# A change to a kernel

A Trainium2 kernel in raw Bass. Each change is traced through the code before it is run; then its result is given, and at the end why.

## The inputs

From the reference program:

~~~python
kernel_name = 'mk_audio_tower_d1_tok_audfeat768_r4_ad7947'
~~~

The reference program's inputs, by name, type and shape:

~~~text
x: float32 [32, 375, 192]
L0_tok_gamma: float32 [192]
L0_tok_beta: float32 [192]
L0_tok_w: float32 [192]
L0_tok_b: float32 [1]
L0_attn_w_qkv: float32 [192, 576]
L0_attn_b_qkv: float32 [576]
L0_attn_w_l: float32 [12, 12]
L0_attn_b_l: float32 [12]
L0_attn_w_w: float32 [12, 12]
L0_attn_b_w: float32 [12]
L0_attn_w_proj: float32 [192, 192]
L0_attn_b_proj: float32 [192]
L0_ffn_router_w: float32 [8, 192]
L0_ffn_Wg: float32 [8, 768, 192]
L0_ffn_Wu: float32 [8, 768, 192]
L0_ffn_Wd: float32 [8, 192, 768]
~~~

## The kernel

This version passes the check below. Parts that the changes do not touch are left out, as marked.

~~~python
import concourse.bass as bass
# ... lines 2 to 7 stand in the diff
ACT = mybir.ActivationFunctionType
AX = mybir.AxisListType
B, N, C = 32, 375, 192
KEEP = int(N * 0.7)
H, D = 12, 16
E, F = 8, 768
EPS = 1e-5
SCALE = D ** -0.5
TPP = 3
NP = N // TPP
# ... lines 18 to 20 left out
TILE = 88
SIZES = [TILE, TILE, KEEP - 2 * TILE]
CH = C // 2
# ... lines 24 to 30 stand in the diff
    return (KEEP * (h + 1) - 1) // 128
def last_head(r):
    return (128 * r + rows_of(r) - 1) // KEEP
def before(r, ring):
# ... lines 35 to 40 stand in the diff
REGION = -(-T // 128) * 128
TILES = (2 * T + E * 127) // 128
TILES += TILES % 2
SLOTS = -(-(E * REGION + (TILES + 2) * 128) // 128 ** 2) * 128 ** 2
HF = F // 2
COLS = B * 3
def build(nc, x, gamma, beta, tok_w, tok_b, w_qkv, b_qkv, w_l, b_l, w_w, b_w, w_proj, b_proj,
          router_wT, WgT, WuT, WdT, out, xs, who, n_rows):
    outer = ExitStack()
    with outer:
        outer.enter_context(nc.allow_non_contiguous_dma(reason="biases and slot numbers"))
        def sem(name):
            return outer.enter_context(nc.semaphore(name))
        def alloc(ctx, name, shape, dt=F32):
            return ctx.enter_context(nc.sbuf_tensor(name, shape, dt))
        def sb(name, shape, dt=F32):
            return alloc(outer, name, shape, dt)
        bank = [outer.enter_context(nc.psum_tensor(f"bank{i}", [128, 512], F32)) for i in range(8)]
        ident = sb("ident", [128, 128])
        ones = sb("ones", [128, 128])
        upper = sb("upper", [TILE, TILE])
        iota8 = sb("iota8", [TILE, 3, E])
        valid = sb("valid", [TILE, 3, E])
# ... lines 64 to 69 stand in the diff
        gw = alloc(sel, "gw", [NP, C])
        gtmp = alloc(sel, "gtmp", [NP, 2, C])
# ... lines 72 to 86 left out
        x_out = alloc(sel, "x_out", [NP, 2, TPP, XW])
        above = alloc(sel, "above", [NP, 2, TPP])
# ... lines 89 to 124 stand in the diff
        n2T = alloc(att, "n2T", [CH, 2, KEEP])
        st2 = alloc(att, "st2", [TILE, 3, 6])
# ... lines 127 to 138 left out
        ed1 = alloc(att, "ed1", [TILE, 3])
        pos = alloc(att, "pos", [TILE, 3, E])
# ... lines 141 to 150 stand in the diff
        wu = alloc(ffn, "wu", [CH, 2 * E * F])
        wd = alloc(ffn, "wd", [128, E * (F // 128) * C])
# ... lines 153 to 182 left out
        scattered = [sem(f"scattered{i}") for i in range(2)]
        dve_rank = sem("dve_rank")
        w_loaded, ww_loaded = sem("w_loaded"), sem("ww_loaded")
        bl_loaded = sem("bl_loaded")
        prep_ready = sem("prep_ready")
        x_in_loaded, x_in_used = sem("x_in_loaded"), sem("x_in_used")
        x_res_loaded, x_res_ready = sem("x_res_loaded"), sem("x_res_ready")
# ... lines 190 to 206 stand in the diff
        att_over = sem("att_over")
# ... lines 208 to 231 left out
            def link(self, ins):
                self.mark(ins)
                self.sync()
            def end(self):
                assert self.n == self.per, (self.n, self.per)
        def wait_apart(eng, signal, value, passed):
            eng.wait_ge(signal, value)
            eng.sem_inc(passed, 1)
# ... lines 240 to 254 stand in the diff
            sp.sem_inc(n_stored, 32)
            xv = x.rearrange("b (p t) c -> p b t c", t=TPP)
# ... lines 257 to 282 stand in the diff
            def load_x(b):
                sp.dma_start(x_in[:, 0:2, :], xs[bass.ds(b * N, 2 * TILE), :].rearrange("(t p) w -> p t w", p=TILE)).then_inc(x_in_loaded, 16)
                sp.dma_start(x_in[0:SIZES[2], 2, :], xs[bass.ds(b * N + 2 * TILE, SIZES[2]), :]).then_inc(x_in_loaded, 16)
            def load_res(b):
                sp.dma_start(x_res[:, 0:2, :], xs[bass.ds(b * N, 2 * TILE), 0:C].rearrange("(t p) w -> p t w", p=TILE)).then_inc(x_res_loaded, 16)
                sp.dma_start(x_res[0:SIZES[2], 2, :], xs[bass.ds(b * N + 2 * TILE, SIZES[2]), 0:C]).then_inc(x_res_loaded, 16)
            def store(b):
                sp.wait_ge(hres_ready, b + 1)
                sp.dma_start(out[bass.ds(b * KEEP, 2 * TILE), :].rearrange("(t p) w -> p t w", p=TILE), hres[:, 0:2, :]).then_inc(h_stored, 16)
                sp.dma_start(out[tok_rows(b, 2), :], hres[0:SIZES[2], 2, :]).then_inc(h_stored, 16)
# ... lines 293 to 307 stand in the diff
            sp.dma_start(wg[:], WgT.rearrange("p k n -> p (k n)")).then_inc(fw_loaded, 16)
            sp.dma_start(wu[:], WuT.rearrange("p k n -> p (k n)")).then_inc(fw_loaded, 16)
            sp.dma_start(wd[:], WdT).then_inc(fw_loaded, 16)
            sp.wait_ge(tab_ready, 1)
            sp.wait_ge(ids_sent, 16 * 6 * B)
            def load_who(i, s, n):
                at = sp.value_load(tile_at[0:1, bass.ds(i, 1)], min_val=0, max_val=SLOTS - 128)
# ... lines 315 to 324 left out
        def _(pool):
# ... lines 326 to 332 left out
            ch.link(pool.iota(iota8[:], pattern=[[0, 3], [1, E]], base=0, channel_multiplier=0,
                              allow_small_or_imprecise_dtypes=True))
            ch.link(pool.memset(valid[:], 1.0))
            ch.link(pool.affine_select(out=valid[:], in_=valid[:], compare_op=ALU.is_gt, fill=0.0, base=KEEP,
                                       pattern=[[-TILE, 3], [0, E]], channel_multiplier=-1))
            ch.link(pool.iota(run[:], pattern=[[REGION, E]], base=0, channel_multiplier=0,
                              allow_small_or_imprecise_dtypes=True))
            ch.link(pool.memset(earlier[:], 1.0))
            for t in range(TPP):
                ch.link(pool.affine_select(out=earlier[:, t, :].rearrange("p (a q) -> p a q", a=TPP),
                                           in_=earlier[:, t, :].rearrange("p (a q) -> p a q", a=TPP),
                                           compare_op=ALU.is_gt, fill=0.0, base=t,
                                           pattern=[[-1, TPP], [-TPP, NP]], channel_multiplier=TPP))
# ... lines 346 to 351 stand in the diff
                for s in range(2):
                    pool.wait_ge(place_ready, 2 * i + s + 1)
                    wait_apart(pool, xout_ready, 2 * i + s + 1, pool_passed)
                    for t in range(TPP):
                        pool.indirect_dma_start(out=xs, out_offset=bass.IndirectOffsetOnAxis(ap=place[:, s, t:t + 1], axis=0),
# ... lines 357 to 382 stand in the diff
                    n = SIZES[t]
                    ins = pool.tensor_tensor(x_res[0:n, t, :], x_res[0:n, t, :], bp[0:n, :], ALU.add)
                ins.then_inc(x_res_ready, 1)
            def inv_std(b):
                pool.wait_ge(ve_ready, b + 1)
                pool.tensor_tensor(ra[:], ve[:], half[:], ALU.pow).then_inc(pow_ready, 1)
            def send_ids(b):
                wait_apart(pool, slots_ready, b + 1, pool_passed)
                for t in range(3):
                    n = SIZES[t]
# ... lines 393 to 417 stand in the diff
            ch.link(pool.iota(tix[:], pattern=[[1, TILES + 2]], base=0, channel_multiplier=0,
                              allow_small_or_imprecise_dtypes=True))
            ch.link(pool.iota(base8[:], pattern=[[REGION, E]], base=0, channel_multiplier=0,
                              allow_small_or_imprecise_dtypes=True))
# ... lines 422 to 457 left out
        def _(act):
# ... lines 459 to 461 left out
            def spread(i, first=False):
                for s in range(2):
                    b = 2 * i + s
                    act.wait_ge(rows_ready, b + 1)
                    src = score[:, bass.ds(b * TPP, TPP)].unsqueeze(2).to_broadcast([NP, TPP, NP])
                    nc.scalar.activation(sc_wide[:, s], src, ACT.Copy).then_inc(wide_ready, 1)
                    if not first:
                        act.wait_ge(scattered[s], 16 * TPP * i)
                    nc.scalar.activation(x_out[:, s].rearrange("p t w -> p (t w)"), xe[:, bass.ds(b * TPP * XW, TPP * XW)],
                                         ACT.Copy).then_inc(xout_ready, 1)
# ... lines 472 to 478 stand in the diff
                    ins = nc.scalar.activation(hnT[:, j, :], bank[6 + j][0:CH, 0:KEEP], ACT.Copy)
                ins.then_inc(hnT_ready, 1)
            def n2T_out(b):
                act.wait_ge(n2T_psum, b + 1)
                for j in range(2):
                    ins = nc.scalar.activation(n2T[:, j, :], bank[6 + j][0:CH, 0:KEEP], ACT.Copy)
                ins.then_inc(n2T_ready, 1)
            def q_head(b, g):
                for j in range(2):
                    ins = nc.scalar.activation(qh[:, j, g * KEEP:(g + 1) * KEEP], qs[:, j, :], ACT.Copy,
                                               scale=wl[:, j, g:g + 1])
                ins.then_inc(qh_ready, 1)
            def exp_out(b, r):
# ... lines 492 to 532 stand in the diff
            def gate(i, k):
                act.wait_ge(gu_psum, 2 * i + k + 1)
                wait(act, hh_ready, 2 * i + k - 1)
                nc.scalar.activation(sg[:, k * HF:(k + 1) * HF], bank[2 * k][:, 0:HF], ACT.Silu).then_inc(silu_done, 1)
# ... lines 537 to 555 left out
        def _(pe):
            pe.sem_inc(rows_ready, 2)
            pe.wait_ge(consts_ready, 1)
            with pe.Fori(0, B // 2) as i:
                for s in range(2):
# ... lines 561 to 563 left out
                    for t in range(TPP):
                        ins = pe.transpose(bank[s][0:NP, t * NP:(t + 1) * NP], sc_wide[:, s, t, :], ident[0:NP, 0:NP])
# ... lines 566 to 571 stand in the diff
                        ins = pe.transpose(bank[6 + j][0:CH, TILE * t:TILE * t + n], hn[0:n, t, j * CH:(j + 1) * CH], ident[0:n, 0:n])
                ins.then_inc(hnT_psum, 1)
            def qk_in(b, which, signal):
                for c in range(2):
                    for k in range(2):
                        ins = pe.matmul(bank[6 + c][0:CH, 0:KEEP], wq[:, k, which * C + c * CH:which * C + (c + 1) * CH], hnT[:, k, :],
                                        start=(k == 0), stop=(k == 1))
                ins.then_inc(signal, 1)
            def v_in(b):
                for t in range(3):
                    n = SIZES[t]
                    dst = bank[6 + t // 2][0:n, (t % 2) * C:(t % 2) * C + C]
                    for k in range(2):
                        ins = pe.matmul(dst, hnT[:, k, TILE * t:TILE * t + n], wq[:, k, 2 * C:3 * C], start=(k == 0), stop=(k == 1))
# ... lines 586 to 596 stand in the diff
                if r == 0:
                    pe.wait_ge(kT_ready, b + 1)
# ... lines 599 to 627 stand in the diff
                    for k in range(2):
                        ins = pe.matmul(dst, oT[:, k, TILE * t:TILE * t + n], wp[:, k, :], start=(k == 0), stop=(k == 1))
                ins.then_inc(proj_psum, 1)
            def n2T_in(b):
                pe.wait_ge(n2_ready, b + 1)
                for j in range(2):
                    for t in range(3):
                        n = SIZES[t]
                        ins = pe.transpose(bank[6 + j][0:CH, TILE * t:TILE * t + n], n2[0:n, t, j * CH:(j + 1) * CH], ident[0:n, 0:n])
                ins.then_inc(n2T_psum, 1)
            def route_in(b):
                pe.wait_ge(n2T_ready, b + 1)
                for t in range(3):
                    n = SIZES[t]
                    for k in range(2):
                        ins = pe.matmul(bank[6][0:n, E * t:E * t + E], n2T[:, k, TILE * t:TILE * t + n], rw[:, k, :], start=(k == 0), stop=(k == 1))
                ins.then_inc(router_psum, 1)
            def pos_in(b):
# ... lines 646 to 701 stand in the diff
            pe.wait_ge(tab_ready, 1)
# ... lines 703 to 748 left out
            h_turn(TILES - 1, 1)
            down(TILES - 1, expert(TILES - 1))
        @block.vector
        def _(dve):
            dve.sem_inc(rows_used, 2)
            ch = Chain(dve, dve_prep, 0)
            dve.wait_ge(tokp_loaded, 64)
            ch.link(dve.scalar_tensor_tensor(out=junk[:, 0, 0:C], in0=gtmp[:, 1], scalar=1.0, in1=gw[:], op0=ALU.mult, op1=ALU.mult, accum_out=c1[:]))
# ... lines 757 to 795 left out
            with dve.Fori(0, B // 2) as i:
                for s in range(2):
# ... lines 798 to 807 left out
                    dve.sem_inc(rows_used, 1)
                    dve.wait_ge(xout_ready, b + 1)
                    rk.link(dve.scalar_tensor_tensor(out=place[:, s], in0=above[:, s], scalar=row0[:, bass.ds(b, 1)], in1=equal[:, s],
                                                     op0=ALU.add, op1=ALU.add))
# ... lines 812 to 820 stand in the diff
                for t in range(3):
                    n = SIZES[t]
                    ins = dve.tensor_scalar(hn[0:n, t, :], x_in[0:n, t, 0:C], x_in[0:n, t, C:C + 1], x_in[0:n, t, C + 1:C + 2],
                                            ALU.subtract, ALU.mult)
                ins.then_inc(hn_ready, 1)
                dve.wait_ge(hn_ready, b + 1)
                dve.sem_inc(x_in_used, 1)
            def q_out(b):
                dve.wait_ge(q_psum, b + 1)
                wait(dve, qh_ready, b * H)
                for c in range(2):
                    ins = dve.tensor_scalar(qs[:, c, :], bank[6 + c][0:CH, 0:KEEP], bqk[:, c:c + 1], SCALE, ALU.add, ALU.mult)
                ins.then_inc(qs_ready, 1)
# ... lines 834 to 855 stand in the diff
                dve.tensor_reduce(nmax[0:n, r:r + 1], bank[r % 2][0:n, 0:KEEP], AX.X, ALU.max, negate=True).then_inc(max_done, 1)
            def row_bias(b, r):
                n = rows_of(r)
                dve.wait_ge(max_done, b * RT + r + 1)
                dve.tensor_scalar(nbias[0:n, r:r + 1], nmax[0:n, r:r + 1], bl[0:n, r:r + 1], bl[0:n, r:r + 1],
                                  ALU.subtract, ALU.add).then_inc(bias_ready, 1)
            def row_recip(b, r):
                n = rows_of(r)
                dve.wait_ge(exp_done, b * RT + r + 1)
                dve.reciprocal(rz[0:n, r:r + 1], zsum[0:n, r:r + 1]).then_inc(rz_done, 1)
# ... lines 866 to 884 stand in the diff
            def hres_out(b):
                c = post_c
                c.start(b)
                dve.wait_ge(proj_psum, b + 1)
# ... lines 889 to 944 left out
            def slot_out(b):
# ... lines 946 to 952 left out
                dve.sem_inc(pos_used, 1)
                c.link(dve.tensor_tensor(posm[:], oh[:], pos[:].unsqueeze(1).to_broadcast([TILE, 2, 3, E]), ALU.mult))
                c.link(dve.tensor_reduce(slots[:].rearrange("p t k -> p k t"), posm[:], AX.X, ALU.add))
                dve.tensor_copy(slot_u[:], slots[:].rearrange("p t k -> p k t"))
# ... lines 957 to 1014 stand in the diff
            L(dve.tensor_scalar(cnti[:], cnt[:], 127.0, None, ALU.add))
# ... lines 1016 to 1080 left out
    ins = [nc.dram_tensor(name, a.shape, mybir.dt.from_np(a.dtype), kind="ExternalInput").ap() for name, a in arrays.items()]
# ... lines 1082 to 1088 left out
~~~

## The check

Each version is built for the chip and then run in the instruction-level simulator with its race detector on. The run must end, and the outputs must be finite and agree with the reference within bounds. A version can fail by a data race, a semaphore race, a deadlock, NaN or inf, wrong values, a read of memory that it has not written, or a refusal by the build. The simulator fills memory that was never written with NaN and refuses most reads of bytes that still belong to an earlier tile.

## Change 1, to the kernel above

~~~diff
--- before.py
+++ after.py
@@ -2,6 +2,7 @@
 from concourse import mybir
 from contextlib import ExitStack
 F32 = mybir.dt.float32
+F32R = mybir.dt.float32r
 U32 = mybir.dt.uint32
 I32 = mybir.dt.int32
 ALU = mybir.AluOpType
@@ -24,7 +25,9 @@
 ROWS = H * KEEP
 RT = -(-ROWS // 128)
 P_RING = 4
-LAG = 3
+CA = 128
+CB = C - CA
+LAG_T, LAG_LO, LAG_AV, LAG_ACC = 2, 3, 4, 5
 def rows_of(r):
     return min(128, ROWS - 128 * r)
 def last_tile(h):
@@ -35,6 +38,9 @@
     if r >= ring:
         return r - ring + 1
     return max(q for q in range(RT) if q % ring == r % ring) + 1 - RT
+HEAD_PARTS = [(h, 0, h * D) for h in range(CA // D)] + \
+    [(h, 1, h * D - CA + twice) for h in range(CA // D, H) for twice in (0, CB)]
+W_LOADS = 8 + H + 2 * len(HEAD_PARTS)
 BL_PARTS = [(g, r, max(g * KEEP - 128 * r, 0), min((g + 1) * KEEP - 128 * r, 128))
             for g in range(H) for r in range(g * KEEP // 128, last_tile(g) + 1)]
 T = B * KEEP
@@ -64,6 +70,21 @@
         run = sb("run", [TILE, E])
         tile_e = sb("tile_e", [1, TILES + 2], I32)
         tile_at = sb("tile_at", [1, TILES + 2], I32)
+        att = ExitStack()
+        wq = alloc(att, "wq", [CH, 2, 3 * C])
+        bqk = alloc(att, "bqk", [CH, 4])
+        bv = alloc(att, "bv", [TILE, C])
+        wl = alloc(att, "wl", [CH, 2, H])
+        bl = alloc(att, "bl", [128, RT])
+        ww = alloc(att, "ww", [128, 2, H])
+        bw = alloc(att, "bw", [128, 2])
+        wp = alloc(att, "wp", [128, 2, C])
+        bp = alloc(att, "bp", [TILE, C])
+        rw = alloc(att, "rw", [CH, 2, E])
+        half = alloc(att, "half", [TILE, 3])
+        nobody = alloc(att, "nobody", [128, SLOTS // 128, 2], U32)
+        blank = alloc(att, "blank", [128, C])
+        idc = alloc(att, "idc", [TILE, 3])
         sel = ExitStack()
         xe = alloc(sel, "xe", [NP, B * TPP * XW])
         xe4 = xe[:].rearrange("p (b t w) -> p b t w", b=B, t=TPP)
@@ -89,36 +110,23 @@
         equal = alloc(sel, "equal", [NP, 2, TPP])
         place = alloc(sel, "place", [NP, 2, TPP], U32)
         sel.close()
-        att = ExitStack()
-        wq = alloc(att, "wq", [CH, 2, 3 * C])
-        bqk = alloc(att, "bqk", [CH, 4])
-        bv = alloc(att, "bv", [TILE, C])
-        wl = alloc(att, "wl", [CH, 2, H])
-        bl = alloc(att, "bl", [128, RT])
-        ww = alloc(att, "ww", [TILE, H, H, D])
-        wwt = alloc(att, "wwt", [TILE, H * H])
-        bw = alloc(att, "bw", [CH, 2])
-        wp = alloc(att, "wp", [CH, 2, C])
-        bp = alloc(att, "bp", [TILE, C])
-        rw = alloc(att, "rw", [CH, 2, E])
-        half = alloc(att, "half", [TILE, 3])
         x_in = alloc(att, "x_in", [TILE, 3, XW])
         hn = alloc(att, "hn", [TILE, 3, C])
         hnT = alloc(att, "hnT", [CH, 2, KEEP])
         qs = alloc(att, "qs", [CH, 2, KEEP])
-        kT = alloc(att, "kT", [CH, 2, KEEP])
+        kT = alloc(att, "kT", [CH, 2 * 2 * KEEP])
         v = alloc(att, "v", [TILE, 3, C])
-        vb_next = alloc(att, "vb_next", [CH, 2])
-        vb = alloc(att, "vb", [CH, 2])
+        vb = alloc(att, "vb", [128, 2])
         qh = alloc(att, "qh", [CH, 2, ROWS])
-        vh = alloc(att, "vh", [TILE, H, 3, C])
+        vs = alloc(att, "vs", [TILE, 3, 2 * CA + 4 * CB], F32R)
         nmax = alloc(att, "nmax", [128, RT])
         nbias = alloc(att, "nbias", [128, RT])
         zsum = alloc(att, "zsum", [128, RT])
         rz = alloc(att, "rz", [128, RT])
-        prob = alloc(att, "prob", [128, P_RING, KEEP])
-        pT = alloc(att, "pT", [TILE, 3, ROWS])
-        oT = alloc(att, "oT", [CH, 2, KEEP])
+        prob = alloc(att, "prob", [128, P_RING, 3 * TILE])
+        p_hi = alloc(att, "p_hi", [TILE, 3, ROWS], F32R)
+        p_lo = alloc(att, "p_lo", [TILE, 3, ROWS], F32R)
+        oT = alloc(att, "oT", [128, 2, KEEP])
         x_res = alloc(att, "x_res", [TILE, 3, C])
         hres = alloc(att, "hres", [TILE, 3, C])
         n2 = alloc(att, "n2", [TILE, 3, C])
@@ -141,10 +149,7 @@
         posm = alloc(att, "posm", [TILE, 2, 3, E])
         slots = alloc(att, "slots", [TILE, 3, 2])
         slot_u = alloc(att, "slot_u", [TILE, 2, 3], U32)
-        idc = alloc(att, "idc", [TILE, 3])
         who_out = alloc(att, "who_out", [TILE, 2, 3, 2], U32)
-        nobody = alloc(att, "nobody", [128, SLOTS // 128, 2], U32)
-        blank = alloc(att, "blank", [128, C])
         att.close()
         ffn = ExitStack()
         wg = alloc(ffn, "wg", [CH, 2 * E * F])
@@ -190,17 +195,19 @@
         hn_ready, hnT_psum, hnT_ready = sem("hn_ready"), sem("hnT_psum"), sem("hnT_ready")
         q_psum, qs_ready, k_psum, kT_ready = sem("q_psum"), sem("qs_ready"), sem("k_psum"), sem("kT_ready")
         v_psum, v_ready, vb_psum, vb_ready = sem("v_psum"), sem("v_ready"), sem("vb_psum"), sem("vb_ready")
-        vb_kept = sem("vb_kept")
-        qh_ready, vh_ready = sem("qh_ready"), sem("vh_ready")
+        vhi_ready, vlo_ready = sem("vhi_ready"), sem("vlo_ready")
+        qh_ready = sem("qh_ready")
         s_psum, max_done, bias_ready = sem("s_psum"), sem("max_done"), sem("bias_ready")
         exp_done, rz_done, prob_ready = sem("exp_done"), sem("rz_done"), sem("prob_ready")
-        t_psum, pT_ready, av_done, oT_ready = sem("t_psum"), sem("pT_ready"), sem("av_done"), sem("oT_ready")
+        t_psum, p_hi_ready, p_lo_ready = sem("t_psum"), sem("p_hi_ready"), sem("p_lo_ready")
+        u_psum, acc_done = sem("u_psum"), sem("acc_done")
         proj_psum, hres_ready, n2_ready = sem("proj_psum"), sem("hres_ready"), sem("n2_ready")
         ve_ready, pow_ready = sem("ve_ready"), sem("pow_ready")
         n2T_psum, n2T_ready, router_psum, lg_ready = sem("n2T_psum"), sem("n2T_ready"), sem("router_psum"), sem("lg_ready")
         oh_ready, pos_psum, pos_used = sem("oh_ready"), sem("pos_psum"), sem("pos_used")
         dl_ready, ed_ready = sem("dl_ready"), sem("ed_ready")
         slots_ready, ids_sent = sem("slots_ready"), sem("ids_sent")
+        blank_ready = sem("blank_ready")
         ids_zeroed, ids_free = sem("ids_zeroed"), sem("ids_free")
         dve_post, dve_route, dve_slot = sem("dve_post"), sem("dve_route"), sem("dve_slot")
         h_stored, n_stored = sem("h_stored"), sem("n_stored")
@@ -240,15 +247,22 @@
         def wait(eng, signal, value):
             if not isinstance(value, int) or value > 0:
                 eng.wait_ge(signal, value)
-        def batches(eng, body, edge):
-            body(0, False, True)
+        def batches(eng, body):
+            body(0, False, True, True)
             with eng.Fori(1, B - 1) as b:
-                body(b, True, True)
-            body(B - 1, True, False)
-            edge()
+                body(b, True, True, True)
+            body(B - 1, True, True, False)
+            body(B, True, False, False)
         def tok_rows(b, t):
             return bass.ds(b * KEEP + TILE * t, SIZES[t])
-        PROJ, N2T, ROUTE, POS, HNT, QQ, VV, VB = 2, 7, 10, 13, 15, 17, 18, 20
+        PROJ, N2T, ROUTE, POS = 7, 14, 16, 19
+        HN, HNT, QQ, KK, VV, VB = 0, 2, 4, 5, 9, 11
+        def lagging(b, r, lag, prev, this):
+            if r >= lag:
+                return [(b, r - lag)] if this else []
+            return [(b - 1, r - lag + RT)] if prev else []
+        def lagging_heads(b, r, lag, prev, this):
+            return [(bb, h) for bb, q in lagging(b, r, lag, prev, this) for h in range(H) if last_tile(h) == q]
         @block.sync
         def _(sp):
             sp.sem_inc(h_stored, 32)
@@ -257,26 +271,23 @@
             for g in range(GROUPS):
                 for b in range(g * BG, g * BG + BG):
                     sp.dma_start(xe4[:, b, :, 0:C], xv[:, b]).then_inc(x_loaded[g], 16)
-            for s in range(2):
-                sp.wait_ge(scattered[s], 16 * TPP * (B // 2))
+            half_rows = w_proj[CA:C, :]
             for dst, src in ((wq[:], w_qkv.rearrange("(j p) n -> p j n", p=CH)),
-                             (wp[:], w_proj.rearrange("(j p) n -> p j n", p=CH)),
+                             (wp[:, 0, :], w_proj[0:CA, :]), (wp[0:CB, 1, :], half_rows), (wp[CB:CA, 1, :], half_rows),
                              (rw[:], router_wT.rearrange("(j p) n -> p j n", p=CH)),
                              (bqk[:], b_qkv[0:2 * C].rearrange("(j p) -> p j", p=CH)),
                              (bv[:], b_qkv[2 * C:3 * C].partition_broadcast(TILE)),
-                             (bp[:], b_proj.partition_broadcast(TILE)),
-                             (wwt[:], w_w.rearrange("a b -> (a b)").partition_broadcast(TILE)),
-                             ):
+                             (bp[:], b_proj.partition_broadcast(TILE))):
                 sp.dma_start(dst, src).then_inc(w_loaded, 16)
-            heads = CH // D
-            for j in range(2):
-                for g in range(heads):
-                    hd = j * heads + g
-                    sp.dma_start(wl[g * D:(g + 1) * D, j, :], w_l[hd].partition_broadcast(D)).then_inc(w_loaded, 16)
-                    sp.dma_start(bw[g * D:(g + 1) * D, j:j + 1], b_w[hd:hd + 1].partition_broadcast(D)).then_inc(w_loaded, 16)
+            for hd in range(H):
+                p, j = hd * D % CH, hd * D // CH
+                sp.dma_start(wl[p:p + D, j, :], w_l[hd].partition_broadcast(D)).then_inc(w_loaded, 16)
+            for hd, j, p in HEAD_PARTS:
+                sp.dma_start(ww[p:p + D, j, :], w_w[:, hd].partition_broadcast(D)).then_inc(w_loaded, 16)
+                sp.dma_start(bw[p:p + D, j:j + 1], b_w[hd:hd + 1].partition_broadcast(D)).then_inc(w_loaded, 16)
             for g, r, lo, hi in BL_PARTS:
                 sp.dma_start(bl[lo:hi, r:r + 1], b_l[g:g + 1].partition_broadcast(hi - lo)).then_inc(bl_loaded, 16)
-            wait(sp, prep_ready, 1)
+            sp.wait_ge(blank_ready, 1)
             sp.dma_start(who.rearrange("(p n) o -> p n o", p=128), nobody[:]).then_inc(ids_zeroed, 16)
             sp.dma_start(n_rows[T:T + 128, :], blank[:]).then_inc(ids_zeroed, 16)
             sp.dma_start(out[T:T + 128, :], blank[:]).then_inc(ids_zeroed, 16)
@@ -293,15 +304,18 @@
                 sp.wait_ge(n2_ready, b + 1)
                 sp.dma_start(n_rows[bass.ds(b * KEEP, 2 * TILE), :].rearrange("(t p) w -> p t w", p=TILE), n2[:, 0:2, :]).then_inc(n_stored, 16)
                 sp.dma_start(n_rows[tok_rows(b, 2), :], n2[0:SIZES[2], 2, :]).then_inc(n_stored, 16)
+            for s in range(2):
+                sp.wait_ge(scattered[s], 16 * TPP * (B // 2))
             load_x(0)
-            def body(b, post, pre):
-                if pre:
+            def body(b, prev, this, nxt):
+                if nxt:
                     sp.wait_ge(x_in_used, b + 1)
                     load_x(b + 1)
-                if post:
+                if prev:
                     store(b - 1)
-                load_res(b)
-            batches(sp, body, lambda: store(B - 1))
+                if this:
+                    load_res(b)
+            batches(sp, body)
             sp.wait_ge(att_over, 4)
             sp.wait_ge(n_stored, 32 * B + 32)
             sp.wait_ge(h_stored, 32 * B + 32)
@@ -346,6 +360,13 @@
             ch.link(pool.iota(row0[:], pattern=[[N, B]], base=0, channel_multiplier=0,
                               allow_small_or_imprecise_dtypes=True))
             pool.sem_inc(consts_ready, 1)
+            ch.link(pool.memset(half[:], -0.5))
+            ch.link(pool.iota(nobody[:, :, 0].rearrange("p (a q) -> p a q", q=128), pattern=[[0, SLOTS // 128 // 128], [1, 128]], base=T, channel_multiplier=0))
+            ch.link(pool.memset(nobody[:, :, 1], 0))
+            ch.link(pool.memset(blank[:], 0.0))
+            ch.link(pool.iota(idc[:], pattern=[[TILE, 3]], base=0, channel_multiplier=1,
+                              allow_small_or_imprecise_dtypes=True))
+            pool.sem_inc(blank_ready, 1)
             for dst, src in ((gtmp[:, 0], gamma), (gtmp[:, 1], beta), (gw[:], tok_w), (tb[:], tok_b)):
                 pool.dma_start(dst, src.partition_broadcast(NP)).then_inc(tokp_loaded, 16)
             with pool.Fori(0, B // 2) as i:
@@ -357,26 +378,19 @@
                                                 in_=x_out[:, s, t, :], in_offset=None).then_inc(scattered[s], 16)
             for s in range(2):
                 pool.wait_ge(scattered[s], 16 * TPP * (B // 2))
-            ch.link(pool.memset(half[:], -0.5))
-            ch.link(pool.iota(nobody[:, :, 0].rearrange("p (a q) -> p a q", q=128), pattern=[[0, SLOTS // 128 // 128], [1, 128]], base=T, channel_multiplier=0))
-            ch.link(pool.memset(nobody[:, :, 1], 0))
-            ch.link(pool.memset(blank[:], 0.0))
             ch.link(pool.memset(hres[:], 0.0))
             ch.link(pool.memset(n2[:], 0.0))
             ch.link(pool.memset(lg[:], 0.0))
-            ch.link(pool.iota(idc[:], pattern=[[TILE, 3]], base=0, channel_multiplier=1,
-                              allow_small_or_imprecise_dtypes=True))
+            ch.link(pool.memset(v[:], 0.0))
+            ch.link(pool.memset(vb[:], 0.0))
+            ch.link(pool.memset(vs[:].bitcast(F32), 0.0))
+            ch.link(pool.memset(prob[:], 0.0))
             pool.sem_inc(prep_ready, 1)
-            def v_heads(b, done_before):
-                pool.wait_ge(v_ready, b + 1)
-                for h in range(H):
-                    if done_before:
-                        pool.wait_ge(av_done, (b - 1) * H + h + 1)
-                    for t in range(3):
-                        n = SIZES[t]
-                        ins = pool.tensor_tensor(vh[0:n, h, t, :], v[0:n, t, :],
-                                                 ww[0:n, h].rearrange("p g d -> p (g d)"), ALU.mult)
-                    ins.then_inc(vh_ready, 1)
+            def v_lo(b):
+                pool.wait_ge(vhi_ready, b + 1)
+                pool.tensor_tensor(vs[:, :, CA:2 * CA], v[:, :, 0:CA], vs[:, :, 0:CA].bitcast(F32), ALU.subtract)
+                pool.tensor_tensor(vs[:, :, 2 * CA + CB:2 * CA + 2 * CB], v[:, :, CA:C],
+                                   vs[:, :, 2 * CA:2 * CA + CB].bitcast(F32), ALU.subtract).then_inc(vlo_ready, 1)
             def residual(b):
                 pool.wait_ge(x_res_loaded, 32 * b + 32)
                 for t in range(3):
@@ -393,25 +407,20 @@
                     for k in range(2):
                         pool.indirect_dma_start(out=who, out_offset=bass.IndirectOffsetOnAxis(ap=slot_u[0:n, k, t:t + 1], axis=0),
                                                 in_=who_out[0:n, k, t, :], in_offset=None).then_inc(ids_sent, 16)
-            def body(b, post, pre):
-                if post:
+            def body(b, prev, this, nxt):
+                if this:
+                    v_lo(b)
+                if prev:
                     inv_std(b - 1)
+                if this:
+                    residual(b)
+                if prev:
                     send_ids(b - 1)
-                if b is not None:
-                    residual(b)
-                if post:
                     pool.wait_ge(ids_sent, 16 * 6 * b)
                     pool.sem_inc(ids_free, 1)
-                if pre:
-                    v_heads(b + 1, True)
-            wait(pool, prep_ready, 2)
             pool.wait_ge(ids_zeroed, 48)
             pool.sem_inc(ids_free, 1)
-            v_heads(0, False)
-            def edge():
-                inv_std(B - 1)
-                send_ids(B - 1)
-            batches(pool, body, edge)
+            batches(pool, body)
             pool.wait_ge(ids_sent, 16 * 6 * B)
             pool.sem_inc(att_over, 1)
             pool.wait_ge(att_over, 4)
@@ -472,7 +481,7 @@
             spread(0, True)
             with act.Fori(1, B // 2) as i:
                 spread(i)
-            wait(act, prep_ready, 2)
+            act.wait_ge(prep_ready, 1)
             def hnT_out(b):
                 act.wait_ge(hnT_psum, b + 1)
                 for j in range(2):
@@ -492,41 +501,51 @@
                 n = rows_of(r)
                 act.wait_ge(bias_ready, b * RT + r + 1)
                 wait(act, t_psum, b * RT + before(r, P_RING))
-                nc.scalar.activation(prob[0:n, r % P_RING, :], bank[r % 2][0:n, 0:KEEP], ACT.Exp,
+                nc.scalar.activation(prob[0:n, r % P_RING, 0:KEEP], bank[r % 2][0:n, 0:KEEP], ACT.Exp,
                                      bias=nbias[0:n, r:r + 1], accum_out=zsum[0:n, r:r + 1]).then_inc(exp_done, 1)
+            def p_hi_out(b, r):
+                n = rows_of(r)
+                act.wait_ge(t_psum, b * RT + r + 1)
+                nc.scalar.activation(p_hi[:, :, 128 * r:128 * r + n],
+                                     bank[2 + r % 2][0:TILE, 0:384].rearrange("p (t q) -> p t q", t=3)[:, :, 0:n],
+                                     ACT.Copy).then_inc(p_hi_ready, 1)
+            def v_hi(b):
+                act.wait_ge(v_ready, b + 1)
+                wait(act, u_psum, b * 2 * H)
+                nc.scalar.activation(vs[:, :, 0:CA], v[:, :, 0:CA], ACT.Copy)
+                nc.scalar.activation(vs[:, :, 2 * CA:2 * CA + CB], v[:, :, CA:C], ACT.Copy)
+                nc.scalar.activation(vs[:, :, 2 * CA + 2 * CB:2 * CA + 3 * CB], v[:, :, CA:C], ACT.Copy).then_inc(vhi_ready, 1)
             def soft2(b):
                 act.wait_ge(dl_ready, b + 1)
                 nc.scalar.activation(ed[:], dl[:], ACT.Exp).then_inc(ed_ready, 1)
-            def body(b, post, pre):
+            def body(b, prev, this, nxt):
                 for r in range(RT):
-                    exp_out(b, r)
-                    if post and r == N2T + 1:
+                    if this:
+                        exp_out(b, r)
+                    for bb, q in lagging(b, r, LAG_T, prev, this):
+                        p_hi_out(bb, q)
+                    if this and r == LAG_ACC:
+                        v_hi(b)
+                    if nxt and r == HNT:
+                        hnT_out(b + 1)
+                    if prev and r == N2T:
                         n2T_out(b - 1)
-                    if post and r == ROUTE + 1:
+                    if prev and r == ROUTE + 1:
                         soft2(b - 1)
-                    if pre and r == HNT + 1:
-                        hnT_out(b + 1)
-                    if pre and r == QQ + 2:
-                        act.wait_ge(qs_ready, b + 2)
-                    if pre and r >= QQ + 2:
-                        for g in (2 * (r - QQ - 2), 2 * (r - QQ - 2) + 1):
-                            if g < H and last_tile(g) <= r - 1:
-                                act.wait_ge(s_psum, b * RT + last_tile(g) + 1)
-                                q_head(b + 1, g)
-                                sent[0] = g + 1
-                if pre:
-                    for g in range(sent[0], H):
+                    heads = [g for g in range(H) if nxt and max(last_tile(g), QQ + 1) + 1 == r]
+                    for g in heads:
+                        if g == 0:
+                            act.wait_ge(qs_ready, b + 2)
                         act.wait_ge(s_psum, b * RT + last_tile(g) + 1)
                         q_head(b + 1, g)
-            sent = [0]
+                    if this and r == 0 and prev:
+                        act.wait_ge(s_psum, b * RT)
+                        q_head(b, H - 1)
             hnT_out(0)
             act.wait_ge(qs_ready, 1)
             for g in range(H):
                 q_head(0, g)
-            def edge():
-                n2T_out(B - 1)
-                soft2(B - 1)
-            batches(act, body, edge)
+            batches(act, body)
             act.wait_ge(n2T_ready, B)
             act.sem_inc(att_over, 1)
             act.wait_ge(att_over, 4)
@@ -566,6 +585,7 @@
                     ins.then_inc(rows_ready, 1)
             def hnT_in(b):
                 pe.wait_ge(hn_ready, b + 1)
+                wait(pe, pos_used, b - 1)
                 for j in range(2):
                     for t in range(3):
                         n = SIZES[t]
@@ -586,11 +606,9 @@
                 ins.then_inc(v_psum, 1)
             def vb_in(b):
                 pe.wait_ge(v_ready, b + 1)
-                for j in range(2):
+                for j, (c, m) in enumerate(((0, CA), (CA, CB))):
                     for t in range(3):
-                        n = SIZES[t]
-                        ins = pe.matmul(bank[6][0:CH, j:j + 1], v[0:n, t, j * CH:(j + 1) * CH], ones[0:n, 0:1],
-                                        start=(t == 0), stop=(t == 2))
+                        ins = pe.matmul(bank[6][0:m, j:j + 1], v[:, t, c:c + m], ones[0:TILE, 0:1], start=(t == 0), stop=(t == 2))
                 ins.then_inc(vb_psum, 1)
             def scores(b, r):
                 n = rows_of(r)
@@ -599,29 +617,31 @@
                 pe.wait_ge(qh_ready, b * H + last_head(r) + 1)
                 wait(pe, exp_done, b * RT + before(r, 2))
                 for k in range(2):
-                    ins = pe.matmul(bank[r % 2][0:n, 0:KEEP], qh[:, k, 128 * r:128 * r + n], kT[:, k, :], start=(k == 0), stop=(k == 1))
+                    ins = pe.matmul(bank[r % 2][0:n, 0:KEEP], qh[:, k, 128 * r:128 * r + n],
+                                    kT[:, bass.ds((b & 1) * 2 * KEEP + k * KEEP, KEEP)], start=(k == 0), stop=(k == 1))
                 ins.then_inc(s_psum, 1)
             def turn(b, r):
                 n = rows_of(r)
                 pe.wait_ge(prob_ready, b * RT + r + 1)
-                wait(pe, pT_ready, b * RT + before(r, 2))
-                for t in range(3):
-                    m = SIZES[t]
-                    ins = pe.transpose(bank[2 + r % 2][0:m, 128 * t:128 * t + n], prob[0:n, r % P_RING, TILE * t:TILE * t + m], ident[0:n, 0:n])
+                wait(pe, p_lo_ready, b * RT + before(r, 2))
+                for t in range(3):
+                    ins = pe.transpose(bank[2 + r % 2][0:TILE, 128 * t:128 * t + n], prob[0:n, r % P_RING, TILE * t:TILE * t + TILE], ident[0:n, 0:n])
                 ins.then_inc(t_psum, 1)
             def av(b, h):
-                pe.wait_ge(pT_ready, b * RT + last_tile(h) + 1)
-                pe.wait_ge(vh_ready, b * H + h + 1)
                 if h == 0:
-                    wait(pe, oT_ready, b)
-                for j in range(2):
-                    for t in range(3):
-                        m = SIZES[t]
-                        ins = pe.matmul(bank[4 + j][0:CH, 0:KEEP], vh[0:m, h, t, j * CH:(j + 1) * CH], pT[0:m, t, h * KEEP:(h + 1) * KEEP],
-                                        start=(h == 0 and t == 0), stop=(h == H - 1 and t == 2))
-                ins.then_inc(av_done, 1)
+                    pe.wait_ge(vlo_ready, b + 1)
+                pe.wait_ge(p_lo_ready, b * RT + last_tile(h) + 1)
+                at = slice(h * KEEP, (h + 1) * KEEP)
+                hi_a, lo_a, hl_b, h0_b = (slice(c, c + CA) for c in range(0, 4 * CA, CA))
+                for j, products in enumerate((((hi_a, p_hi), (hi_a, p_lo), (lo_a, p_hi)), ((hl_b, p_hi), (h0_b, p_lo)))):
+                    wait(pe, acc_done, 2 * (b * H + h) + j - 1)
+                    for n, (part, p) in enumerate(products):
+                        for t in range(3):
+                            ins = pe.matmul(bank[4 + j][:, 0:KEEP], vs[:, t, part], p[:, t, at],
+                                            start=(n == 0 and t == 0), stop=(n == len(products) - 1 and t == 2))
+                    ins.then_inc(u_psum, 1)
             def proj(b):
-                pe.wait_ge(oT_ready, b + 1)
+                pe.wait_ge(acc_done, 2 * H * (b + 1))
                 for t in range(3):
                     n = SIZES[t]
                     dst = bank[6 + t // 2][0:n, (t % 2) * C:(t % 2) * C + C]
@@ -646,56 +666,54 @@
                 pe.wait_ge(oh_ready, b + 1)
                 pe.matmul(bank[7][0:TILE, 0:3 * E], upper[:], ohs[:].rearrange("p t e -> p (t e)"), start=True, stop=True)
                 pe.matmul(bank[7][0:TILE, 3 * E:6 * E], ones[0:TILE, 0:TILE], ohs[:].rearrange("p t e -> p (t e)"), start=True, stop=True).then_inc(pos_psum, 1)
-            def body(b, post, pre):
-                av_next = 0
-                for r in range(RT + LAG + 1):
-                    if r < RT:
+            def body(b, prev, this, nxt):
+                for r in range(RT):
+                    if this:
                         scores(b, r)
-                    if 0 <= r - LAG < RT:
-                        turn(b, r - LAG)
-                    if post and r == PROJ:
-                        proj(b - 1)
-                    if post and r == N2T:
-                        n2T_in(b - 1)
-                    if post and r == ROUTE:
-                        route_in(b - 1)
-                    if post and r == POS:
-                        pos_in(b - 1)
-                    if pre and r == HNT:
-                        if post:
-                            pe.wait_ge(pos_used, b)
+                    for bb, q in lagging(b, r, LAG_T, prev, this):
+                        turn(bb, q)
+                    for bb, h in lagging_heads(b, r, LAG_AV, prev, this):
+                        av(bb, h)
+                    if nxt and r == HNT:
                         hnT_in(b + 1)
-                    if pre and r == QQ:
+                    if nxt and r == QQ:
                         pe.wait_ge(hnT_ready, b + 2)
                         qk_in(b + 1, 0, q_psum)
-                    if pre and r == VV:
+                    if nxt and r == KK:
                         pe.wait_ge(qs_ready, b + 2)
+                        qk_in(b + 1, 1, k_psum)
+                    if prev and r == PROJ:
+                        if nxt:
+                            pe.wait_ge(kT_ready, b + 2)
+                        proj(b - 1)
+                    if nxt and r == VV:
+                        if prev:
+                            pe.wait_ge(hres_ready, b)
+                        else:
+                            pe.wait_ge(kT_ready, b + 2)
                         v_in(b + 1)
-                    if pre and r == VB:
+                    if nxt and r == VB:
                         vb_in(b + 1)
-                    if pre and r == RT:
-                        pe.wait_ge(vb_ready, b + 2)
-                        qk_in(b + 1, 1, k_psum)
-                    while av_next < H and last_tile(av_next) + LAG + 1 <= r:
-                        av(b, av_next)
-                        av_next += 1
-                for h in range(av_next, H):
-                    av(b, h)
-            wait(pe, prep_ready, 2)
+                    if prev and r == N2T:
+                        if nxt:
+                            pe.wait_ge(vb_ready, b + 2)
+                        n2T_in(b - 1)
+                    if prev and r == ROUTE:
+                        route_in(b - 1)
+                    if prev and r == POS:
+                        pos_in(b - 1)
+            pe.wait_ge(prep_ready, 1)
+            pe.wait_ge(w_loaded, 16 * W_LOADS)
             hnT_in(0)
             pe.wait_ge(hnT_ready, 1)
             qk_in(0, 0, q_psum)
             pe.wait_ge(qs_ready, 1)
+            qk_in(0, 1, k_psum)
+            pe.wait_ge(kT_ready, 1)
             v_in(0)
             vb_in(0)
             pe.wait_ge(vb_ready, 1)
-            qk_in(0, 1, k_psum)
-            def edge():
-                proj(B - 1)
-                n2T_in(B - 1)
-                route_in(B - 1)
-                pos_in(B - 1)
-            batches(pe, body, edge)
+            batches(pe, body)
             pe.wait_ge(pos_psum, B)
             pe.sem_inc(att_over, 1)
             pe.wait_ge(att_over, 4)
@@ -812,9 +830,7 @@
                     dve.sem_inc(place_ready, 1)
                     rk.end()
             dve.wait_ge(prep_ready, 1)
-            dve.wait_ge(w_loaded, 16 * (7 + 2 * H))
-            ch.link(dve.tensor_copy(ww[:].rearrange("p h g d -> p (h g) d"), wwt[:].unsqueeze(2).to_broadcast([TILE, H * H, D])))
-            dve.sem_inc(prep_ready, 1)
+            dve.wait_ge(w_loaded, 16 * W_LOADS)
             def hn_make(b):
                 dve.wait_ge(x_in_loaded, 32 * b + 32)
                 wait(dve, hnT_psum, b)
@@ -834,22 +850,20 @@
             def k_out(b):
                 dve.wait_ge(k_psum, b + 1)
                 for c in range(2):
-                    ins = dve.tensor_scalar(kT[:, c, :], bank[6 + c][0:CH, 0:KEEP], bqk[:, 2 + c:3 + c], None, ALU.add)
+                    ins = dve.tensor_scalar(kT[:, bass.ds((b & 1) * 2 * KEEP + c * KEEP, KEEP)], bank[6 + c][0:CH, 0:KEEP], bqk[:, 2 + c:3 + c], None, ALU.add)
                 ins.then_inc(kT_ready, 1)
             def v_out(b):
                 dve.wait_ge(v_psum, b + 1)
-                wait(dve, vh_ready, b * H)
+                wait(dve, vlo_ready, b)
                 for t in range(3):
                     n = SIZES[t]
                     ins = dve.tensor_tensor(v[0:n, t, :], bank[6 + t // 2][0:n, (t % 2) * C:(t % 2) * C + C], bv[0:n, :], ALU.add)
                 ins.then_inc(v_ready, 1)
             def vb_out(b):
                 dve.wait_ge(vb_psum, b + 1)
-                wait(dve, vb_kept, b)
-                dve.tensor_tensor(vb_next[:], bank[6][0:CH, 0:2], bw[:], ALU.mult).then_inc(vb_ready, 1)
-            def vb_keep(b):
-                dve.wait_ge(vb_ready, b + 1)
-                dve.tensor_copy(vb[:], vb_next[:]).then_inc(vb_kept, 1)
+                wait(dve, acc_done, 2 * ((b - 1) * H + 1))
+                dve.tensor_tensor(vb[:, 0:1], bank[6][:, 0:1], bw[:, 0:1], ALU.mult)
+                dve.tensor_tensor(vb[0:CB, 1:2], bank[6][0:CB, 1:2], bw[0:CB, 1:2], ALU.mult).then_inc(vb_ready, 1)
             def row_max(b, r):
                 n = rows_of(r)
                 dve.wait_ge(s_psum, b * RT + r + 1)
@@ -866,19 +880,26 @@
             def row_scale(b, r):
                 n = rows_of(r)
                 dve.wait_ge(rz_done, b * RT + r + 1)
-                dve.tensor_scalar(prob[0:n, r % P_RING, :], prob[0:n, r % P_RING, :], rz[0:n, r:r + 1], None, ALU.mult).then_inc(prob_ready, 1)
-            def pT_out(b, r):
+                dve.tensor_scalar(prob[0:n, r % P_RING, 0:KEEP], prob[0:n, r % P_RING, 0:KEEP], rz[0:n, r:r + 1], None, ALU.mult).then_inc(prob_ready, 1)
+            def p_lo_out(b, r):
                 n = rows_of(r)
-                dve.wait_ge(t_psum, b * RT + r + 1)
-                src = bank[2 + r % 2][0:TILE, 0:384].rearrange("p (t q) -> p t q", t=3)
-                dve.tensor_copy(pT[:, 0:2, 128 * r:128 * r + n], src[:, 0:2, 0:n])
-                dve.tensor_copy(pT[0:SIZES[2], 2, 128 * r:128 * r + n], src[0:SIZES[2], 2, 0:n]).then_inc(pT_ready, 1)
-            def oT_out(b):
-                dve.wait_ge(av_done, b * H + H)
-                dve.wait_ge(vb_kept, b + 1)
+                at = slice(128 * r, 128 * r + n)
+                dve.wait_ge(p_hi_ready, b * RT + r + 1)
+                dve.tensor_tensor(p_lo[:, :, at], bank[2 + r % 2][0:TILE, 0:384].rearrange("p (t q) -> p t q", t=3)[:, :, 0:n],
+                                  p_hi[:, :, at].bitcast(F32), ALU.subtract).then_inc(p_lo_ready, 1)
+            def accumulate(b, h):
+                if h == 0:
+                    wait(dve, proj_psum, b)
+                    dve.wait_ge(vb_ready, b + 1)
                 for j in range(2):
-                    ins = dve.tensor_scalar(oT[:, j, :], bank[4 + j][0:CH, 0:KEEP], vb[:, j:j + 1], None, ALU.add)
-                ins.then_inc(oT_ready, 1)
+                    dve.wait_ge(u_psum, 2 * (b * H + h) + j + 1)
+                    if h == 0:
+                        ins = dve.tensor_scalar(oT[:, j, :], bank[4 + j][:, 0:KEEP], ww[:, j, h:h + 1], vb[:, j:j + 1], ALU.mult, ALU.add)
+                    else:
+                        dve.wait_ge(acc_done, 2 * (b * H + h) + j - 1)
+                        ins = dve.scalar_tensor_tensor(out=oT[:, j, :], in0=bank[4 + j][:, 0:KEEP], scalar=ww[:, j, h:h + 1],
+                                                       in1=oT[:, j, :], op0=ALU.mult, op1=ALU.add)
+                    ins.then_inc(acc_done, 1)
             post_c = Chain(dve, dve_post, 14)
             route_c = Chain(dve, dve_route, 16)
             slot_c = Chain(dve, dve_slot, 9)
@@ -957,58 +978,49 @@
                 c.link(dve.tensor_copy(who_out[:, :, :, 0], idc[:].unsqueeze(1).to_broadcast([TILE, 2, 3])))
                 dve.tensor_scalar(idc[:], idc[:], float(KEEP), None, ALU.add).then_inc(slots_ready, 1)
                 c.end()
-            def body(b, post, pre):
-                for r in range(RT + LAG + 1):
-                    if r < RT:
+            def body(b, prev, this, nxt):
+                for r in range(RT):
+                    if this:
                         row_max(b, r)
-                    if 0 <= r - 1 < RT:
-                        row_recip(b, r - 1)
-                    if r < RT:
+                    for bb, q in lagging(b, r, 1, prev, this):
+                        row_recip(bb, q)
+                    if this:
                         row_bias(b, r)
-                    if 0 <= r - 1 < RT:
-                        row_scale(b, r - 1)
-                    if post and r == 0:
-                        oT_out(b - 1)
-                        dve.wait_ge(oT_ready, b)
-                    if r == 0:
-                        vb_keep(b)
-                    if 0 <= r - LAG - 1 < RT:
-                        pT_out(b, r - LAG - 1)
-                    if post and r == PROJ + 1:
+                    for bb, q in lagging(b, r, 1, prev, this):
+                        row_scale(bb, q)
+                    for bb, q in lagging(b, r, LAG_LO, prev, this):
+                        p_lo_out(bb, q)
+                    for bb, h in lagging_heads(b, r, LAG_ACC, prev, this):
+                        accumulate(bb, h)
+                    if nxt and r == HN:
+                        hn_make(b + 1)
+                    if nxt and r == QQ + 1:
+                        q_out(b + 1)
+                    if nxt and r == KK + 1:
+                        k_out(b + 1)
+                    if prev and r == PROJ + 1:
                         hres_out(b - 1)
-                    if post and r == PROJ + 3:
+                    if prev and r == PROJ + 3:
                         n2_out(b - 1)
-                    if post and r == ROUTE + 1:
+                    if nxt and r == VV + 1:
+                        v_out(b + 1)
+                    if nxt and r == VB + 1:
+                        vb_out(b + 1)
+                    if prev and r == ROUTE + 1:
                         route_out(b - 1)
-                    if post and r == POS + 1:
+                    if prev and r == POS + 1:
                         slot_out(b - 1)
-                    if pre and r == HNT - 3:
-                        hn_make(b + 1)
-                    if pre and r == QQ + 1:
-                        q_out(b + 1)
-                    if pre and r == VV + 1:
-                        v_out(b + 1)
-                    if pre and r == VB + 1:
-                        vb_out(b + 1)
-                if pre:
-                    k_out(b + 1)
             dve.wait_ge(bl_loaded, 16 * len(BL_PARTS))
             hn_make(0)
             q_out(0)
+            k_out(0)
             v_out(0)
             vb_out(0)
-            k_out(0)
-            def edge():
-                oT_out(B - 1)
-                hres_out(B - 1)
-                n2_out(B - 1)
-                route_out(B - 1)
-                slot_out(B - 1)
-            batches(dve, body, edge)
+            batches(dve, body)
             dve.wait_ge(slots_ready, B)
             dve.sem_inc(att_over, 1)
             dve.wait_ge(att_over, 4)
-            dve.wait_ge(prep_ready, 3)
+            dve.wait_ge(prep_ready, 2)
             tb_c = Chain(dve, dve_tab, 0)
             L = tb_c.link
             L(dve.tensor_tensor(cnt[:], run[:], base8[:], ALU.subtract))
~~~

### Trace

1. Hunks in order.
- Constants: `F32R`; `CA` = 128, `CB` = 64; lags 2, 3, 4, 5. `HEAD_PARTS` has 8 + 4·2 = 16 entries, so `W_LOADS` = 8 + 12 + 32 = 52.
- Allocation: the weights, `half`, `nobody`, `blank` and `idc` move above `sel`. `kT` gets two slots, `prob` widens to 264, `oT` to 128 partitions. `vs`, `p_hi`, `p_lo` are new and F32R. `vh`, `wwt`, `vb_next` go.
- Semaphores added: `vhi_ready`, `vlo_ready`, `p_hi_ready`, `p_lo_ready`, `u_psum`, `acc_done`, `blank_ready`.
- `batches` runs bodies 0 to B with three flags; `lagging` reaches back into batch b-1.
- SP: weight loads come earlier; the `scattered` wait moves to just before `load_x(0)`.
- Pool: early constants, memsets of `v`, `vb`, `vs`, `prob`; `v_lo` replaces `v_heads`.
- ACT: `p_hi_out`, `v_hi`, new `q_head` timing.
- PE: `turn`, `av` (banks 4 and 5, one group per head), `vb_in`, new order on banks 6 and 7.
- DVE: `p_lo_out`, `accumulate`, `vb_out`; the final wait is `prep_ready` 2.

2. Counts. KEEP = 262, SIZES = 88, 88, 86, ROWS = 3144, RT = 25, and tile 24 has 72 rows. `last_tile` gives 2, 4, 6, 8, 10, 12, 14, 16, 18, 20, 22, 24. SP issues 8 + 12 + 2·16 = 52 loads on `w_loaded`, matching `16 * W_LOADS` = 832. `prep_ready`: DVE's increment is removed and the final wait drops from 3 to 2. The second increment sits in lines left out, after `att_over`.

3. Moved allocations. Can early writes hit `sel` bytes? The moved tiles are allocated before `sel`, so they are disjoint from it. Pool's memsets over old `sel` bytes follow `pool.wait_ge(scattered[s], 16 * TPP * (B // 2))`. `load_x(0)` follows SP's copy of that wait. The DMAs of `nobody` and `blank` wait on `blank_ready`. The new permanent bytes are about 4608 (`wq`) + 1536 (`wp`) + 3·768 + small tiles + `nobody`. The sizes of `sel` are left out, so no total can be formed. In `att`, `p_hi` + `p_lo` = 75456 B and `vs` = 6144 B replace `pT` 37728, `vh` 27648 and `ww` 9216, a growth near 9 KiB with `kT`.

4. Unwritten bytes. `turn` reads `prob` columns 0:264. Columns 262:264 are zero from the memset and never rewritten, so `p_hi` rows 86 and 87 of t = 2 are zero. `v[86:88, 2]` stays zero from its memset, and `vs[:, :, 448:512]` stays zero, serving as the upper half of `h0_b`. `vb[64:128, 1]` is zero, `bw` and `ww` are loaded on all 128 partitions for both j, and `vb_out` reads `bank[6][0:CB, 1:2]` only where `vb_in` wrote. Every read has a writer.

5. Arithmetic. Bank 4 holds hi·hi + hi·lo + lo·hi for channels 0:128. In bank 5, partitions 0:64 hold hi_b·p_hi + hi_b·p_lo and partitions 64:128 hold lo_b·p_hi. `wp[CB:CA, 1, :]` repeats `half_rows`, so `proj` adds both halves. `ww[p, j, h]` = `w_w[h, hd]`, equal to the old `ww[., h, g]` = `w_w[h, g]`. The bias `vb` enters once, at h = 0. The values agree with the old formula.

6. Banks 2 and 3. `turn(b, r)` waits `p_lo_ready` for tile r-2. `p_lo_out` waits `p_hi_ready`, so the ACT read and the DVE read of the bank are in sequence. Are `p_hi` and `p_lo` overwritten before `av(b-1, h)` reads them? `p_hi_out(b, q)` waits for `turn(b, q)` at PE step q+2. `av(b-1, 11)` runs at step 3 of body b but covers columns 2882:3144, tiles 22 to 24. Tile 22 of batch b turns at step 24, and the Trainium skill (PSUM — Partial Sum Buffer) states that matmuls complete in program order. Ordered.

7. Banks 4 and 5. `av` waits `acc_done` ≥ 2(bH+h)+j-1, which is the previous head's accumulate on that bank: for b = 0, h = 1, j = 0 it is 1. The read-modify-write of `oT` waits on the same value. `accumulate(b, 0)` waits `proj_psum` b before overwriting `oT`. Timing: `av(b, 0)` at PE step 6, `proj(b-1)` at step 7 needs `acc_done` 24b from DVE step 4, and `accumulate(b, 0)` is at DVE step 7. No cycle.

8. Banks 6 and 7 in a middle body, for b = 5. The sequence is: `hnT_in(6)` waits `pos_used` 5, from `slot_out(3)` being 4 and `slot_out(4)` being 5. In `hnT_in(b+1)` the argument is 6, so the value is 6-1 = 5, which needs `slot_out(4)`. `slot_out(b-1)` = `slot_out(4)` runs in body 5 at DVE step 20, while `hnT_in(6)` sits at PE step 2 of body 5.

9. That count needs checking. `dve.sem_inc(pos_used, 1)` runs once per `slot_out`, so after `slot_out(k)` the value is k+1. Before body b, `slot_out(0..b-2)` have run, giving b-1. `hnT_in(b+1)` evaluates `wait(pe, pos_used, b - 1)` with its own parameter b+1, so it asks for b. Value b needs `slot_out(b-1)`. The old code waited for the same b, but with HNT = 15 after POS = 13. Now HNT = 2 and POS = 19.

10. First trips. `hnT_in(0)` asks -1 and `hnT_in(1)` in body 0 asks 0; both are skipped as integers. Body 1 calls `hnT_in(2)` at step 2 and asks `pos_used` ≥ 1. `slot_out(0)` is at DVE step 20 of body 1 and consumes `pos_psum` from `pos_in(0)`, at PE step 19 of body 1, behind the blocked wait. DVE also stalls earlier: `row_max(1, 3)` waits `s_psum` from `scores(1, 3)`, which PE issues after `hnT_in(2)`. No printed line pre-increments `pos_used`; the printed pre-increments are `h_stored`, `n_stored`, `rows_ready`, `rows_used` and `ids_free`. The old wait for b after `slot_out(b-1)` fits a start of zero. PE and DVE wait on each other in body 1.

11. Does something fail before body 1? In body 0, `v_hi(0)` runs at ACT step 5 while `vb_in(0)` has only read `v`. `v_out(1)` waits `vlo_ready` 1, which follows `vhi_ready`, and DVE's `vb_out(0)` has waited `vb_psum`. `kT` slot 1 is written while slot 0 is read. `q_head(1, g)` waits `s_psum` for `last_tile(g)`, and head 11 (condition r = 25) is deferred to step 0 of body 1, where `scores(1, 0)` needs only `qh_ready` 13. `v_in(1)` waits `kT_ready` 2. Pool's `v_lo` reads `vs` hi columns and writes disjoint lo columns. Nothing unordered appears.

12. Operands. The F32R outputs come from ACT, DVE and Pool in SBUF, and both `av` operands are F32R. `p_lo_out` takes one PSUM input, and Pool touches no PSUM. On engine writes of float32r the Trainium skill does not say, so a refusal by the build remains a residual risk that the printed lines do not show.

13. Weighing. The cycle of steps 9 and 10 is certain on every schedule: `hnT_in(2)` needs `pos_used` 1 at step 2, and that increment depends on `pos_in(0)` at step 19 of the same PE stream. No race or unwritten read precedes it. A build refusal over float32r or space ranks below as merely possible. The forecast is a deadlock in body 1.

Verdict before the run: it deadlocks (chance of passing: 4 in 100).

### Result

The version deadlocked.

~~~text
DeadlockException: Deadlock detected!
simulate(): machine quiescent with 27 timeline(s) still parked — deadlock:
  core 0 I-1995: parked on SemWait { wait: SyncWait { sync_type: semaphore, id: 166, ant_name: Some("pos_used"), wait_mode: sem_ge_reg, wait_value: None, wait_reg: Some("PE_PE_batches_fori_1890_i_snap_1893") }, receive_overhead_ns: 29 }
  core 0 I-476: parked on SemWait { wait: SyncWait { sync_type: semaphore, id: 141, ant_name: Some("vhi_ready"), wait_mode: sem_ge_reg, wait_value: None, wait_reg: Some("Pool_tmp_473") }, receive_overhead_ns: 35 }
  core 0 I-4824: parked on SemWait { wait: SyncWait { sync_type: semaphore, id: 144, ant_name: Some("s_psum"), wait_mode: sem_ge_reg, wait_value: None, wait_reg: Some("DVE_tmp_4821") }, receive_overhead_ns: 7 }
[cut]
~~~

## Trying a fix

Steps 9 and 10 found this: I-1995 is PE's register wait on `pos_used` in `hnT_in`; `s_psum` (I-4824) and `vhi_ready` (I-476) are DVE and Pool behind it. The bank's earlier reader is `slot_out(b - 2)` of the called batch, so the offset must be 2.

~~~diff
--- before.py
+++ after.py
@@ -586,5 +586,5 @@
             def hnT_in(b):
                 pe.wait_ge(hn_ready, b + 1)
-                wait(pe, pos_used, b - 1)
+                wait(pe, pos_used, b - 2)
                 for j in range(2):
                     for t in range(3):
~~~

Body b now asks `pos_used` for b - 1, which `slot_out(b - 2)` supplied in body b - 1; body 1 asks 0. That is still the last reader of bank 7 before the transposes, and `route_out` precedes it on DVE. In body 1, `vb_out(1)` precedes `hn_make(2)`, so bank 6 is free too. The other waits around the batch edge trace without a cycle. A hidden race or a numeric fault in later bodies is the remaining risk. Chance of passing: 87 in 100.

The patched version passed the check.

The run confirms the offset; the patched version was not run on a chip. It cures the fault: `pos_used` still guards the bank, and no overlap or part of the change is given up. The cause's "`slot_out(b - 2)` of the called batch" is false: for a called batch b the count b - 2 comes from `slot_out(b - 3)`. The forecast's `slot_out(b - 2)`, counted from the body, is right. That `slot_out` reads bank 7 before `dve.sem_inc(pos_used, 1)`, and that `route_out` is the last reader of bank 6 before the next transposes, rest on lines left out; the pass under the race detector fits both. No other printed place needs the mend.

## Why change 1 failed

The rule comes from the code: a wait must not ask for a count whose increment depends on work that lies later in the waiting engine's own stream. Before the change PE waited for the same b, but at `HNT` = 15, after `POS` = 13, so `pos_in(b - 1)` was already issued and `slot_out(b - 1)` could follow. A chip would hang too (not run): the Trainium skill, "Debugging Trainium Hangs", names unsatisfiable semaphore waits as a cause of hangs.

The trace in hindsight. Steps 9 and 10 decided it and hold. Step 3's "growth near 9 KiB with `kT`" is right for the tiles it lists (9104 B) but leaves out the removed `wwt` (576) and `vb_next` (8), the new `ww` (+96) and the wider `prob` (+32); with them, 75456 + 6144 + 2096 + 32 − 37728 − 27648 − 9216 − 576 + 96 − 8 = 8648 B, about 8.4 KiB. Steps 9 and 10 rested on left-out lines for the single increment, the zero start and the `pos_psum` wait; the message fits them. Step 2 guessed a second `prep_ready` increment in left-out lines; the patched version ends past `dve.wait_ge(prep_ready, 2)`, so the count is reached, though its place stays a guess. The build accepted the float32r operands and the space, and the patched version's values passed, which closes steps 3, 5 and 12 for this check.

To carry over. When a semaphore wait moves into a helper called with `b + 1`, or to an earlier step of a pipelined loop, evaluate its value on the first trip where it is positive. Check that the increment meeting it does not depend on work issued later on the waiting engine.
